# A change to a kernel

A Trainium2 kernel in raw Bass. Each change is traced through the code before it is run; then its result is given, and at the end why.

## The inputs

From the reference program:

~~~python
kernel_name = 'mk_decoder_preln_d1_seqx_r4_e81e9e'
~~~

The reference program's inputs, by name, type and shape:

~~~text
x: float32 [16, 256, 256]
ctx_1024: float32 [16, 256, 256]
L0_attn_W_qkv: float32 [16, 256, 48]
L0_attn_W_out: float32 [16, 16, 256]
L0_xattn_ifgate_w: float32 [16, 768]
L0_xattn_ifgate_b: float32 [16]
L0_xattn_outnorm_w: float32 [256]
L0_ffn_router_w: float32 [256, 8]
L0_ffn_router_b: float32 [8]
L0_ffn_expert_up: float32 [8, 1024, 256]
L0_ffn_expert_down: float32 [8, 256, 1024]
~~~

## The kernel

This version passes the check below. Parts that the changes do not touch are left out, as marked.

~~~python
import numpy as np
import concourse.bass as bass
from concourse import mybir
from contextlib import ExitStack
F32 = mybir.dt.float32
BF = mybir.dt.bfloat16
I32 = mybir.dt.int32
ALU = mybir.AluOpType
ACT = mybir.ActivationFunctionType
AX = mybir.AxisListType
B, S, D = 16, 256, 256
NT = B * 2
NH = 16
MH = 8
E = 8
TOK = B * S
NTILE = 71
REG = TOK + 128
XROWS = E * REG + (NTILE - TOK * 2 // 128) * 128
ROW = 260
NEG = -1.0e30
KF1 = 3
NQ = 3
LAG = 9
EARLY = 16
TBATCH = 9
ONES = float(np.array([0x3F803F80], np.uint32).view(np.float32)[0])
C_ID, C_MASK, C_U, C_SEL, C_M0, C_M1, C_TOK, C_EK, C_J, C_DUMP, C_RB, C_S0, C_IN, C_DN, C_END = (
    0, 128, 256, 384, 416, 417, 418, 450, 458, 529, 530, 538, 540, 544, 552)
class Signal:
    def __init__(self, sem, keys, step=1):
        self.sem = sem
        self.value = {k: step * (i + 1) for i, k in enumerate(keys)}
    def at(self, *key):
        return self.value.get(key, 0)
class Chain:
    def __init__(self, sem):
        self.sem, self.n = sem, 0
    def up(self):
        self.n += 1
        return 1
class Waits:
    def __init__(self, e):
        self.e, self.have = e, {}
    def wait_ge(self, sem, n):
        if n > self.have.get(id(sem), 0):
            self.have[id(sem)] = n
            self.e.wait_ge(sem, n)
def ok(b):
    return 0 <= b < B
# ... lines 51 to 207 left out
def of(steps, kind):
    return [s[1:] for s in steps if s[0] == kind]
def build(nc, x, ctx_in, ctx_t, wqkv, wout, wg, bg, gain, wr, br, wup, wdn, cst, out):
    xs = nc.dram_tensor("xs_scr", (XROWS, ROW), F32, kind="Internal").ap()
    osc = nc.dram_tensor("o_scr", (B, D * S), F32, kind="Internal").ap()
    qsc = nc.dram_tensor("q_scr", (B, 128, 2048), BF, kind="Internal").ap()
    gsc = nc.dram_tensor("g_scr", (9, 128, 256), BF, kind="Internal").ap()
    st = ExitStack()
    with st:
        def sb(name, shape, dt, c=st):
            return c.enter_context(nc.sbuf_tensor(name, shape, dt))
        def sem(name):
            return st.enter_context(nc.semaphore(name))
        def sig(name, keys, step=1):
            return Signal(sem(name), keys, step)
        pairs = [st.enter_context(nc.psum_tensor(f"pair{i}", [128, 2, 512], F32)) for i in range(4)]
        banks = [pairs[i // 2][:, i % 2, :] for i in range(8)]
        XB = sb("XB", [128, NT, ROW], F32)
        WU = sb("WU", [128, E * 4096], BF)
        CF = sb("CF", [128, C_END], F32)
# ... lines 228 to 234 left out
        WR = sb("WR", [128, 2, 8], F32)
        BG = sb("BG", [128, 24], F32)
        EM = sb("EM", [128, 2, 128], F32)
        GN = sb("GN", [128, 2], F32)
        dsel = sb("dsel", [128, 2, 32], F32)
        stat = sb("stat", [128, 2, 2, 6], F32)
        LS = sb("LS", [128, 4, 2, 5], F32)
        STG = sb("STG", [128, 2, 512], F32)
        idf = CF[:, C_ID:C_ID + 128]
# ... lines 244 to 246 left out
        def xb(b):
            return XB[:, 2 * b:2 * b + 2, 0:256]
# ... lines 249 to 251 left out
        RBie = sb("RBie", [128, EARLY], I32)
        t8ie = sb("t8ie", [128, E], I32)
        PMe = sb("PMe", [128, E], F32)
# ... lines 255 to 257 left out
        K = sb("K", [128, NQ, 2, 2, 256], F32, ca)
        Q = sb("Q", [128, NQ, 2, 256], F32, ca)
        Mp = sb("Mp", [128, 2, 2, 4, 32], BF, ca)
        MT = sb("MT", [128, 2, 256], BF, ca)
# ... lines 262 to 271 left out
        QN = sb("QN", [128, 2, 256], F32, ca)
        CnT = sb("CnT", [128, 2, 256], F32, ca)
        SPL = sb("SPL", [128, 2, 2048], BF, ca)
        Gq = sb("Gq", [128, 512], F32, ca)
        G = Gq[:, :].rearrange("p (k t c) -> p k t c", k=2, t=2)
# ... lines 277 to 280 left out
        MM = sb("MM", [64, 256], F32, ca)
# ... lines 282 to 285 left out
        PT = sb("PT", [128, 4, 2048], F32, ca)
        WQf = PT[:, 0, 0:1536].rearrange("p (k c) -> p k c", k=2)
        WO = OTs[:, 0:2, :]
# ... lines 289 to 293 left out
        LR = sb("LR", [128, 2, 3, 2, 256], BF, cl)
        CX = sb("CX", [128, 2, 2, 256], F32, cl)
        Q1 = sb("Q1", [128, 3072], BF, cl)
        cl.close()
        NX, NY, NF = 8, 3, NTILE - EARLY
        Hh = sb("Hh", [128, 2, 1024], BF)
        Hl = sb("Hl", [128, 2, 1024], BF)
        XTs = sb("XTs", [128, 2, 2, 2, 128], BF)
        yt = sb("yt", [128, 2, 256], F32)
        ix = sb("ix", [128, NX, 2], F32)
        TE = sb("TE", [128, NF], F32)
        TEi = sb("TEi", [128, NF], I32)
        RBi = sb("RBi", [128, NF], I32)
        RB = sb("RB", [128, NF], F32)
        t8 = sb("t8", [128, 8, E], F32)
        t8i = sb("t8i", [128, E], I32)
        cni = sb("cni", [128, E], I32)
        te8 = sb("te8", [128, 67, E], F32)[:, 0:NF, :]
        spare = sb("spare", [128, 168], F32)
        WD = sb("WD", [128, E * 4096], BF)
        WDO = [*range(5), *range(8, 32), *range(5, 8)]
        QS = (WD[:, 5120:8192], Q1[:, :])
        QB = [q[:, 0:2048].rearrange("p (a h k c) -> p a h k c", a=2, h=2, k=2) for q in QS]
        QC = [q[:, 2048:3072].rearrange("p (h k c) -> p h k c", h=2, k=2) for q in QS]
        cb = ExitStack()
        OB = sb("OB", [128, 512], F32)
# ... lines 320 to 322 left out
        hh = sb("hh", [128, 2, 256], F32)
        x3T = sb("x3T", [128, 2, 256], F32)
        SD = sb("SD", [128, 3, 4, 256], F32, cb)
        cb.close()
        XS = XB[:, 0:NX, :]
        Yf = XB[:, NX:NX + NY, 0:256]
        Hf = sb("Hf", [128, 2, 1024], F32)
        steps = list(attn_steps())
        bsteps = list(mlstm_steps())
        dvc, poc = Chain(sem("dve_chain")), Chain(sem("pool_chain"))
        l_c, l_w, l_wo, l_wg, l_z = sem("l_c"), (sem("l_w0"), sem("l_w1")), sem("l_wo"), sem("l_wg"), sem("l_z")
        l_x = [sem(f"l_x{i}") for i in range(4)]
        XPARTS = ((0, 2), (2, 4), (4, 16), (16, 32))
        def x_lane(b):
            return l_x[next(i for i, (t0, t1) in enumerate(XPARTS) if t0 <= 2 * b < t1)]
# ... lines 338 to 342 left out
        def chunk(c):
            dst, src, width = (WU, wup, 128) if c < 32 else (WD, wdn, 256)
            k = c if c < 32 else WDO[c - 32]
            v = dst[:, 1024 * k:1024 * k + 1024].rearrange("p (a h w) -> p a h w", h=2, w=width)
            return src[:, 512 * k:512 * k + 512], v[:, :, 0, :], v[:, :, 1, :], STG[:, c % 2, :].rearrange("p (a w) -> p a w", w=width)
        lns = [s[:2] for s in steps + bsteps if s[0] in ("A0s", "A6s", "B5s")]
        LNK = {k: i % 4 for i, k in enumerate(lns)}
# ... lines 350 to 379 left out
        def pair_of(*user):
            return pairs[place[user] % 4]
        def pair_free(w, *user):
            if place[user] >= 4:
                released(w, *users[place[user] - 4])
        def pair_left(w, k):
            released(w, *[u for i, u in enumerate(users) if i % 4 == k][-1])
# ... lines 387 to 416 left out
        def spl(b):
            return SPL[:, b % 2, :].rearrange("p (s h k c) -> p s h k c", s=2, h=2, k=2)
        def blk(n):
            return PT[:, n % 4, :]
        def high(t):
            return t.bitcast(BF).rearrange("p (c h) -> p c h", h=2)[:, :, 1]
# ... lines 423 to 429 left out
        UN = {u: i for i, u in enumerate(us)}
# ... lines 431 to 437 left out
        t_eb, t_ci, t_rb, l_ze = sem("t_eb"), sem("t_ci"), sem("t_rb"), sem("l_ze")
        tiles = [(j,) for j in range(NTILE)]
        halves = [(j, k) for j in range(NTILE) for k in range(2)]
        l_xs = [sem(f"l_xs{k}") for k in range(NX)]
        l_y = [sem(f"l_y{k}") for k in range(NY)]
        fT, fxh, fxl, fw, fdn, fy1, fy = (sig(n, tiles) for n in ("fT", "fxh", "fxl", "fw", "fdn", "fy1", "fy"))
        upm, gel, hhi, hlo = (sig(n, halves) for n in ("upm", "gel", "hhi", "hlo"))
        xtb, yb = banks[0], (banks[1], banks[4])
        parts = 8 * NTILE + LAG
        within = len(of(bsteps, "moe")) - 1
        def upb(j, k):
            return banks[2 + k] if j < EARLY or j % 2 == 0 else banks[5 + k]
        def upb_before(j):
            return j - 1 if j <= EARLY else j - 2
        def table(first, last, j):
            return first[:, j:j + 1] if j < EARLY else last[:, j - EARLY:j - EARLY + 1]
        def xs_at(j):
            return 16 * (j // NX + 1)
        def y_at(j):
            return 16 * (j // NY + 1)
        ZS, ZD = pairs[0], pairs[1]
        ob, den, tb = banks[4], banks[5], banks[6]
        sums = banks[7][:, 0:32].rearrange("p (t c) -> p t c", t=2)
        cnt = banks[7][:, 96:136]
        ISQ = float(1.0 / (32.0 ** 0.5))
# ... lines 463 to 484 left out
        def gate_rows(q):
            return slice(64 * q, 64 * q + 64)
        def lgp(b):
            c = 32 + 32 * (b // 2 % 2)
            return banks[7][:, c:c + 32]
        RV = CF[:, C_MASK + 64:C_MASK + 64 + 224].rearrange("p (k t c) -> p k t c", k=7, c=8)
        LG, PR, EQ, KY, O1, O2, TOT = (RV[:, k] for k in range(7))
        WV = WGf[:, :, :].rearrange("p a c -> p (a c)")
        MX, SM, KM, W2 = (WV[:, 32 + 4 * k:36 + 4 * k] for k in range(4))
        SS = WV[:, 48:56].rearrange("p (k t) -> p k t", k=2)
        CNT = WV[:, 56:64]
        MB = WV[:, 80:96].bitcast(BF)
        SLI = WV[:, 96:112].bitcast(I32).rearrange("p (r k t) -> p r k t", r=2, k=2)
        ek = CF[:, C_EK:C_EK + 8].rearrange("p (a c) -> p a c", a=1).broadcast_to([128, 4, E])
        def bt(v):
            return v.rearrange("p (t a) -> p t a", a=1).broadcast_to([128, 4, E])
# ... lines 501 to 650 left out
        def tensor_gates(e, w, kind, q, ps):
            if kind == "GT":
                w.wait_ge(g_act.sem, g_act.at("tanh", q))
                for k in range(2):
                    for tt in range(2):
                        t = e.transpose(ps[0:64, 256 * k + 128 * tt:256 * k + 128 * tt + 128], G[:, k, tt, gate_rows(q)], idf)
            else:
                w.wait_ge(g_act.sem, g_act.at("em", q))
                for tt in range(2):
                    t = e.transpose(ps[:, 64 * tt:64 * tt + 64], cs_[:, 128 * tt:128 * tt + 128], idf[0:64, 0:64])
            t.then_inc(g_pe.sem, 1)
# ... lines 662 to 675 left out
        def odd_to(b):
            return b if b % 2 else b - 1
        def heads(u):
            if u < 2:
                return ((u, 0, 0, 0, 256),)
            return ((0, 1, 0, 128, 128), (1, 1, 128, 128, 128))
# ... lines 682 to 808 left out
        def tensor_moe(e, w):
            def transposes(j):
                w.wait_ge(l_xs[j % NX], xs_at(j))
                w.wait_ge(fxl.sem, fxl.at(j - 1))
                for dk in range(2):
                    t = e.transpose(xtb[:, 256 * (j % 2) + 128 * dk:256 * (j % 2) + 128 * dk + 128], XS[:, j % NX, 128 * dk:128 * dk + 128], idf)
                t.then_inc(fT.sem, 1)
            reg = {}
            hands = [e.alloc_register(f"te{k}") for k in range(16)]
            def load8(j):
                if j % 8:
                    return {}
                w.wait_ge(t_eb if j < EARLY else t_rb, 1)
                n = min(8, NTILE - j)
                own = hands[j % 16:j % 16 + n]
                e.reg_load(own, TEie[0:1, j:j + n] if j < EARLY else TEi[0:1, j - EARLY:j - EARLY + n])
                return {j + k: e.snap(own[k], min_val=0, max_val=7) for k in range(n)}
            def part(g):
                if g < 0:
                    w.wait_ge(sd_.sem, sd_.at(B - 1, 2))
                    transposes(0)
                    w.wait_ge(w_lo, 64)
                    return
                j, fm = divmod(g, 8)
                if j < NTILE:
                    r = j % 2
                    if fm == 0:
                        w.wait_ge(fxl.sem, fxl.at(j))
                        reg.update(load8(j))
                    k = fm // 4
                    if fm % 4 == 0:
                        w.wait_ge(gel.sem, gel.at(upb_before(j), k))
                    n = 0
                    for dk in range(2):
                        for hw, hx in ((0, 0), (0, 1), (1, 0)):
                            off = 512 * fm + 256 * dk + 128 * hw
                            t = e.matmul(upb(j, k)[:, 128 * (fm % 4):128 * (fm % 4) + 128], WU[:, bass.ds(reg[j] * 4096 + off, 128)],
                                         XTs[:, r, hx, dk, :], start=n == 0, stop=n == 5)
                            n += 1
                    if fm % 4 == 3:
                        t.then_inc(upm.sem, 1)
                if g >= LAG:
                    i, fk = divmod(g - LAG, 8)
                    r = i % 2
                    w.wait_ge(hlo.sem, hlo.at(i, fk // 4))
                    if fk == 0:
                        w.wait_ge(ob_.sem, ob_.at(B - 1))
                        w.wait_ge(fy.sem, fy.at(i - 2))
                        w.wait_ge(fy1.sem, fy1.at(i - 2))
                    hsl = slice(128 * fk, 128 * fk + 128)
                    e.matmul(yb[r][:, 0:512], Hh[:, r, hsl], WD[:, bass.ds(reg[i] * 4096 + 512 * fk, 512)], start=fk == 0, stop=False,
                             skip_group_check=True)
                    t = e.matmul(yb[r][:, 0:256], Hl[:, r, hsl], WD[:, bass.ds(reg[i] * 4096 + 512 * fk, 256)], start=False, stop=fk == 7,
                                 skip_group_check=True)
                    if fk == 7:
                        t.then_inc(fdn.sem, 1)
                if fm == KF1 and j + 1 < NTILE:
                    transposes(j + 1)
            return part
        def ln_stats(e, w, kind, b):
# ... lines 869 to 875 left out
            for tt in range(2):
                e.bn_stats(stat[:, k % 2, tt, 0:6], src[:, tt, :]).then_inc(dvc.sem, dvc.up())
            w.wait_ge(dvc.sem, dvc.n)
            for tt in range(2):
                e.bn_aggr(mv[:, tt, 0:2], stat[:, k % 2, tt, 0:6]).then_inc(dvc.sem, dvc.up())
            w.wait_ge(dvc.sem, dvc.n)
            e.tensor_scalar(mv[:, :, 2], mv[:, :, 1], 1e-5, None, ALU.add).then_inc(var.sem, 1)
        def vector_setup(e, w):
            w.wait_ge(l_c, 16)
            e.tensor_copy(idb[:, :], idf)
            e.tensor_copy(mkb[:, :], CF[:, C_MASK:C_MASK + 128])
            e.tensor_copy(sel[:, :, :], CF[:, C_S0:C_S0 + 2].rearrange("p (a c) -> p a c", c=1).broadcast_to([128, 2, 128]))
            e.tensor_copy(Ub[:, :], CF[:, C_U:C_U + 128]).then_inc(cbf, 1)
        QKV = (slice(0, 512), slice(512, 768))
# ... lines 890 to 973 left out
        def vector_gate_sums(e, w, m, ps):
            w.wait_ge(gate.sem, gate.at(m))
            e.tensor_tensor(G[:, :, :, 8 * m:8 * m + 8], ps.rearrange("p (t k h) -> p k t h", t=2, k=2),
                            BG[:, 0:16].rearrange("p (k a h) -> p k a h", k=2, a=1).broadcast_to([128, 2, 2, 8]), ALU.add).then_inc(ga_.sem, 1)
# ... lines 978 to 990 left out
        def vector_gate_ends(e, w, q, ps):
            w.wait_ge(g_pe.sem, g_pe.at("emT", q))
            e.tensor_scalar(EM[:, :, gate_rows(q)], ps[:, 0:128].rearrange("p (t c) -> p t c", t=2), 5e-5, None, ALU.add).then_inc(g_dve.sem, 1)
# ... lines 994 to 1011 left out
            def link(t):
                t.then_inc(dvc.sem, dvc.up())
                w.wait_ge(dvc.sem, dvc.n)
# ... lines 1015 to 1111 left out
        def over(v, n):
            return v.rearrange("p (a c) -> p a c", a=1).broadcast_to([128, n, E])
        def tile_nos(j, n):
            return CF[:, C_J + j:C_J + j + n].rearrange("p (j a) -> p j a", a=1).broadcast_to([128, n, E])
        def vector_first(e, w, link):
# ... lines 1117 to 1131 left out
            e.tensor_copy(TEie[:, :], TEe[:, :])
            e.tensor_copy(RBie[:, :], RBe[:, :]).then_inc(t_eb, 1)
        def vector_tables(e, w, link, n):
            if n == 0:
                e.tensor_copy(cni[:, :], CNT).then_inc(t_ci, 1)
                link(e.tensor_tensor(t8[:, 1, :], CNT, CF[:, C_RB:C_RB + 8], ALU.subtract))
                e.tensor_copy(t8[:, 5, :], PMe[:, :])
                link(e.tensor_scalar(t8i[:, :], t8[:, 1, :], 63.5, 1.0 / 128.0, ALU.add, ALU.mult))
                e.tensor_copy(t8[:, 2, :], t8i[:, :])
                link(e.tensor_tensor(t8[:, 5, 1:8], PMe[:, 1:8], PMe[:, 0:7], ALU.subtract))
                e.tensor_scalar(t8[:, 6, :], t8[:, 5, :], -128.0, None, ALU.mult)
                link(e.tensor_tensor(t8[:, 2, :], t8[:, 2, :], t8[:, 5, :], ALU.subtract))
                e.scalar_tensor_tensor(t8[:, 6, 0:7], t8[:, 5, 1:8], 128.0, t8[:, 6, 0:7], ALU.mult, ALU.add)
            elif n == 1:
                e.tensor_tensor_scan(t8[:, 4, :], t8[:, 2, :], t8[:, 2, :], 0.0, ALU.add, ALU.max)
                link(e.tensor_scalar(t8[:, 3, :], t8[:, 2, :], -128.0, float(REG), ALU.mult, ALU.add))
                e.tensor_scalar(t8[:, 7, :], t8[:, 5, :], 128.0, None, ALU.mult)
                link(e.tensor_tensor(te8[:, :, :], over(t8[:, 4, :], NF), tile_nos(0, NF), ALU.is_le))
                e.tensor_tensor(t8[:, 3, :], t8[:, 3, :], t8[:, 6, :], ALU.add)
                link(e.tensor_reduce(TE[:, :], te8[:, :, :], AX.X, ALU.add))
                e.tensor_scalar(TE[:, :], TE[:, :], 7.0, None, ALU.min)
            else:
                link(e.tensor_tensor(te8[:, :, :], te8[:, :, :], over(t8[:, 3, :], NF), ALU.mult))
                e.tensor_copy(TEi[:, :], TE[:, :])
                link(e.tensor_reduce(RB[:, :], te8[:, :, :], AX.X, ALU.add))
                link(e.scalar_tensor_tensor(RB[:, :], CF[:, C_J:C_J + NF], 128.0, RB[:, :], ALU.mult, ALU.add))
                e.tensor_scalar(RBi[:, :], RB[:, :], t8[:, 7, 0:1], None, ALU.add).then_inc(t_rb, 1)
        def vector_moe(e, w):
            def low(j):
                r = j % 2
                w.wait_ge(fxh.sem, fxh.at(j))
                e.tensor_tensor(XTs[:, r, 1, :, :], xtb[:, 256 * r:256 * r + 256].rearrange("p (k c) -> p k c", k=2), XTs[:, r, 0, :, :],
                                ALU.subtract).then_inc(fxl.sem, 1)
            def part(g):
                if g < 0:
                    low(0)
                    return
                j, fm = divmod(g, 8)
                if j < NTILE and fm % 4 == 3:
                    r, k = j % 2, fm // 4
                    hs = slice(512 * k, 512 * k + 512)
                    w.wait_ge(gel.sem, gel.at(j, k))
                    w.wait_ge(fdn.sem, fdn.at(j - 2))
                    e.tensor_copy(Hh[:, r, hs], Hf[:, r, hs]).then_inc(hhi.sem, 1)
                    w.wait_ge(hhi.sem, hhi.at(j, k))
                    e.tensor_tensor(Hl[:, r, hs], Hf[:, r, hs], Hh[:, r, hs], ALU.subtract).then_inc(hlo.sem, 1)
                if g >= LAG and (g - LAG) % 8 == 7:
                    i = (g - LAG) // 8
                    r = i % 2
                    w.wait_ge(fy1.sem, fy1.at(i))
                    if i >= NY:
                        w.wait_ge(l_y[i % NY], y_at(i - NY))
                    e.scalar_tensor_tensor(Yf[:, i % NY, :], yb[r][:, 0:256], ix[:, i % NX, 1:2], yt[:, r, :], ALU.mult, ALU.add).then_inc(fy.sem, 1)
                if fm == KF1 and j + 1 < NTILE:
                    low(j + 1)
            return part
        def scaled(e, k, src, dst):
            for tt in range(2):
                t = e.activation(dst[:, tt, :], src[:, tt, :], ACT.Identity, bias=LS[:, k, tt, 4:5], scale=LS[:, k, tt, 3:4])
            return t
        def scalar_attn(e, w):
            for kind, b, P in steps:
                if kind == "weights" and b < 2:
                    w.wait_ge(l_w[b], 16)
                    e.activation(WQh[:, :, QKV[b]], WQf[:, :, QKV[b]], ACT.Copy).then_inc(wqh, 1)
                elif kind == "A0n":
                    w.wait_ge(rstd.sem, rstd.at("A0s", b))
# ... lines 1199 to 1265 left out
        def scalar_context(e, w, b):
            w.wait_ge(l_cx, 16 * (b + 1))
            w.wait_ge(l_sp[b % 2], 16 * (b // 2))
            w.wait_ge(gate.sem, gate.at(b - 2))
            e.activation(spl(b)[:, 1, 0, :, :], CnT[:, :, :], ACT.Copy).then_inc(ch_.sem, 1)
        def scalar_norm2(e, w, b):
            w.wait_ge(rstd.sem, rstd.at("A6s", b))
            w.wait_ge(qT.sem, qT.at(b - 1))
            scaled(e, LNK["A6s", b], xb(b), QN).then_inc(qn_.sem, 1)
        def scalar_queries(e, w, m, ps):
            w.wait_ge(qT.sem, qT.at(m))
            w.wait_ge(l_sp[m % 2], 16 * (m // 2))
            w.wait_ge(gate.sem, gate.at(m - 2))
            e.activation(spl(m)[:, 0, 0, :, :], ps.rearrange("p (k c) -> p k c", k=2), ACT.Copy).then_inc(qnh.sem, 1)
# ... lines 1280 to 1326 left out
        def scalar_moe(e, w):
            def high(j):
                r = j % 2
                w.wait_ge(fT.sem, fT.at(j))
                w.wait_ge(upm.sem, upm.at(j - 2, 1))
                e.activation(XTs[:, r, 0, :, :], xtb[:, 256 * r:256 * r + 256].rearrange("p (k c) -> p k c", k=2), ACT.Copy).then_inc(fxh.sem, 1)
            def part(g):
                if g < 0:
                    high(0)
                    return
                j, fm = divmod(g, 8)
                if j < NTILE and fm % 4 == 3:
                    r, k = j % 2, fm // 4
                    hs = slice(512 * k, 512 * k + 512)
                    w.wait_ge(upm.sem, upm.at(j, k))
                    w.wait_ge(hlo.sem, hlo.at(j - 2, k))
                    e.activation(Hf[:, r, hs], upb(j, k), ACT.Gelu).then_inc(gel.sem, 1)
                if g >= LAG and (g - LAG) % 8 == 7:
                    i = (g - LAG) // 8
                    r = i % 2
                    w.wait_ge(fdn.sem, fdn.at(i))
                    w.wait_ge(fw.sem, fw.at(i))
                    w.wait_ge(fy.sem, fy.at(i - 2))
                    e.activation(yt[:, r, :], yb[r][:, 256:512], ACT.Copy, scale=ix[:, i % NX, 1:2]).then_inc(fy1.sem, 1)
                if fm == KF1 and j + 1 < NTILE:
                    high(j + 1)
            return part
        def rstds(e, w, kind, b):
            mv = LS[:, LNK[kind, b], :, :]
            w.wait_ge(var.sem, var.at(kind, b))
            w.wait_ge(p_init.sem, p_init.at("half"))
            e.tensor_tensor(mv[:, :, 3], mv[:, :, 2], mhalf[:, 0:2], ALU.pow).then_inc(poc.sem, poc.up())
            w.wait_ge(poc.sem, poc.n)
            for tt in range(2):
                t = e.tensor_scalar(mv[:, tt, 4:5], mv[:, tt, 0:1], mv[:, tt, 3:4], -1.0, ALU.mult, ALU.mult)
            t.then_inc(rstd.sem, 1)
        def pool_split(e, w, c):
            _, hi, lo, s = chunk(c)
            w.wait_ge(l_st[c % 2], 16 * (c // 2 + 1))
            e.tensor_copy(hi, s).then_inc(poc.sem, poc.up())
            w.wait_ge(poc.sem, poc.n)
            e.tensor_tensor(lo, s, hi, ALU.subtract).then_inc(w_lo, 1)
        def gpsimd_attn(e, w):
            e.memset(mhalf[:, :], -0.5).then_inc(p_init.sem, 1)
            e.memset(Vp[:, :, :, :], 0.0).then_inc(poc.sem, poc.up())
            e.memset(Mp[:, :, :, :], 0.0).then_inc(p_init.sem, 1)
            w.wait_ge(poc.sem, poc.n)
# ... lines 1374 to 1379 left out
            def causal(v, n, done):
                dg = v.rearrange("p (g c) -> p g c", g=n)[:, :, 0:128]
                e.affine_select(out=dg, in_=dg, pattern=[[0, n], [1, 128]], compare_op=ALU.is_ge, fill=0.0, base=0,
                                channel_multiplier=-1).then_inc(done.sem, 1)
# ... lines 1384 to 1408 left out
        def pool_context(e, w, b):
            w.wait_ge(ch_.sem, ch_.at(b))
            e.tensor_tensor(spl(b)[:, 1, 1, :, :], CnT[:, :, :], spl(b)[:, 1, 0, :, :], ALU.subtract).then_inc(cl_.sem, 1)
        def gpsimd_mlstm(e, w, experts):
            for kind, b, u in bsteps:
                if kind == "split":
                    _, hi, lo, s = chunk(b)
                    w.wait_ge(w_hi, b - 31)
                    e.tensor_tensor(lo, s, hi, ALU.subtract).then_inc(w_lo, 1)
                elif kind == "B4p":
                    w.wait_ge(ms_.sem, ms_.at(b))
# ... lines 1420 to 1426 left out
                elif kind == "sc":
# ... lines 1428 to 1430 left out
                    e.indirect_dma_start(
                        out=xs, out_offset=bass.IndirectOffsetOnAxis(ap=SLI[:, m % 2, k, tt:tt + 1], axis=0), in_=XB[:, 4 * m + tt, :],
                        in_offset=None, bounds_check=XROWS - 1, oob_is_err=True).then_inc(l_sc[n % 4], 16)
                elif kind == "moe":
                    experts(b)
        def gpsimd_moe(e, w):
            def weights(j):
                q = j % NX
                w.wait_ge(t_eb if j < EARLY else t_rb, 1)
                w.wait_ge(l_xs[q], xs_at(j))
                w.wait_ge(fT.sem, fT.at(min(j, 1)))
                w.wait_ge(fy.sem, fy.at(j - NX))
                e.tensor_scalar(ix[:, q, 0:1], XS[:, q, 259:260], table(TEe, TE, j), XS[:, q, 258:259], ALU.is_equal, ALU.mult).then_inc(poc.sem, poc.up())
                w.wait_ge(poc.sem, poc.n)
                e.tensor_tensor(ix[:, q, 1:2], ix[:, q, 0:1], XS[:, q, 257:258], ALU.add).then_inc(fw.sem, 1)
            def part(g):
                if g < 0:
                    weights(0)
                    return
                j, fm = divmod(g, 8)
                if g >= LAG and (g - LAG) % 8 == 7:
                    i = (g - LAG) // 8
                    w.wait_ge(fy.sem, fy.at(i))
                    if i:
                        w.wait_ge(l_y[(i - 1) % NY], y_at(i - 1))
                    e.indirect_dma_start(
                        out=out, out_offset=bass.IndirectOffsetOnAxis(ap=XS[:, i % NX, 256:257].bitcast(I32), axis=0), in_=Yf[:, i % NY, :],
                        in_offset=None, bounds_check=TOK + 127, oob_is_err=True, compute_op=ALU.add).then_inc(l_y[i % NY], 16)
                if fm == KF1 and j + 1 < NTILE:
                    weights(j + 1)
            return part
        def load_chunk(e, w, c):
            src, _, _, _ = chunk(c)
            if c >= 2:
                w.wait_ge(w_lo, c - 1)
            e.dma_start(STG[:, c % 2, :], src).then_inc(l_st[c % 2], 16)
        def contexts_t(e, w, b):
            w.wait_ge(ch_.sem, ch_.at(b - 1))
            w.wait_ge(cl_.sem, cl_.at(b - 1))
            e.dma_start(CnT[:, :, :], ctx_t[b]).then_inc(l_cx, 16)
        def queries_out(e, w, m):
            w.wait_ge(cl_.sem, cl_.at(m))
            w.wait_ge(qnl.sem, qnl.at(m))
            e.dma_start(qsc[m], SPL[:, m % 2, :]).then_inc(l_sp[m % 2], 16)
        def sync_attn(e, w):
            def load_x(i):
                t0, t1 = XPARTS[i]
                e.dma_start(XB[:, t0:t1, 0:256], xv[:, t0:t1, :]).then_inc(l_x[i], 16)
            e.dma_start(CF[:, :], cst).then_inc(l_c, 16)
            load_x(0)
            e.dma_start(WQf[:, :, 0:512], wqkv[:, :, 0:512]).then_inc(l_w[0], 16)
# ... lines 1482 to 1524 left out
        def merged(e, w, b):
            w.wait_ge(l_o, 32 * (b + 1))
            w.wait_ge(mT.sem, mT.at(b - 2))
            e.dma_start(Mm[:, b % 2, :, :], osc[b, :].rearrange("(k p s) -> p k s", p=128, s=256)).then_inc(l_m[b % 2], 16)
        def gates_out(e, w, q):
            w.wait_ge(g_dve.sem, g_dve.at("pp", q))
            for k in range(2):
                e.dma_start(gsc[6 * k:6 * k + 3, gate_rows(q), :].rearrange("k p c -> p k c"), pp[:, 3 * k:3 * k + 3, :]).then_inc(l_g, 16)
        def contexts(e, w, b):
            w.wait_ge(t2m.sem, t2m.at(B - 1, 1))
            w.wait_ge(pvb.sem, pvb.at(b - 2, 2))
            e.dma_start(CX[:, b % 2, :, :], ctx_in[b].rearrange("(t p) d -> p t d", p=128)).then_inc(l_cb[b % 2], 16)
        def queries(e, w, b):
            r = b % 2
            w.wait_ge(s_.sem, s_.at(b - 2, 2))
            w.wait_ge(qb_z, min(b, 1) + 1)
            w.wait_ge(l_sp[r], 16 * (b // 2 + 1))
            e.dma_start(QC[r].rearrange("p h k c -> p (h k c)"), qsc[b, :, 1024:2048]).then_inc(l_q[r], 16)
            for j in range(4):
                e.dma_start(QB[r][32 * j:32 * j + 32, j % 2, :, :, :].rearrange("p h k c -> p (h k c)"),
                            qsc[b, 32 * j:32 * j + 32, 0:1024]).then_inc(l_q[r], 16)
        def decays(e, w, b):
            r = b % 2
            w.wait_ge(d_.sem, d_.at(b - 2, 2))
            w.wait_ge(lr_z, 1)
            w.wait_ge(l_on, 48)
            w.wait_ge(l_g, 32 * (b // 8 + 1))
            for j in range(4):
                hv = gsc[:, 8 * b:8 * b + 8, :].rearrange("q (k j) c -> q k j c", j=4)[:, :, j, :]
                e.dma_start(LR[32 * j:32 * j + 6, r, 0, :, :], hv[0:6]).then_inc(l_lr[r], 16)
                e.dma_start(LR[32 * j:32 * j + 6, r, 1 + j % 2, :, :], hv[3:9]).then_inc(l_lr[r], 16)
        def sync_mlstm(e, w):
# ... lines 1557 to 1587 left out
            for c in range(E):
                z = e.value_load(cni[0:1, c:c + 1], min_val=REG * c, max_val=REG * c + TOK)
                e.dma_start(xs[bass.ds(z, 128), :], xs[E * REG:E * REG + 128, :]).then_inc(l_ze, 16)
            for k in range(4):
                w.wait_ge(l_sc[k], 16 * 16)
            w.wait_ge(l_ze, 16 * E)
        def tile_rows(e, w, j):
            w.wait_ge(t_eb if j < EARLY else t_rb, 1)
            if j >= NX:
                w.wait_ge(l_y[(j - NX) % NY], y_at(j - NX))
            src = RBie[0:1, j:j + 1] if j < EARLY else RBi[0:1, j - EARLY:j - EARLY + 1]
            row = e.value_load(src, min_val=0, max_val=XROWS - 128)
            e.dma_start(XS[:, j % NX, :], xs[bass.ds(row, 128), :]).then_inc(l_xs[j % NX], 16)
        def sync_moe(e, w):
            for j in range(EARLY, NTILE):
                tile_rows(e, w, j)
            for j in range(NTILE - NY, NTILE):
                w.wait_ge(l_y[j % NY], y_at(j))
        with nc.Block() as block:
            @block.sync
            def _(e):
                w = Waits(e)
                sync_attn(e, w)
                sync_mlstm(e, w)
                sync_moe(e, w)
            @block.gpsimd
            def _(e):
                w = Waits(e)
                gpsimd_attn(e, w)
                experts = gpsimd_moe(e, w)
                gpsimd_mlstm(e, w, experts)
                for g in range(within, parts):
                    experts(g)
                for j in range(NTILE - NY, NTILE):
                    w.wait_ge(l_y[j % NY], y_at(j))
            @block.scalar
            def _(e):
                w = Waits(e)
                scalar_attn(e, w)
                experts = scalar_moe(e, w)
                scalar_mlstm(e, w, experts)
                for g in range(within, parts):
                    experts(g)
            @block.vector
            def _(e):
                w = Waits(e)
                vector_setup(e, w)
                vector_attn(e, w)
                experts = vector_moe(e, w)
                vector_mlstm(e, w, experts)
                for g in range(within, parts):
                    experts(g)
            @block.tensor
            def _(e):
                w = Waits(e)
                tensor_attn(e, w)
                experts = tensor_moe(e, w)
                tensor_mlstm(e, w, experts)
                for g in range(within, parts):
                    experts(g)
_INS = ["x", "ctx", "ctxt", "wqkv", "wout", "wg", "bg", "gain", "wr", "br", "wup", "wdn", "cst"]
def constants():
# ... lines 1650 to 1665 left out
    c[:, C_S0 + 1] = (p % 32 == 2) | (p % 32 == 3)
    c[:, C_TOK:C_TOK + 32] = 128 * np.arange(32)[None, :] + p[:, None]
    c[:, C_EK:C_EK + 8] = 8 - np.arange(8)
    c[:, C_J:C_J + NTILE] = np.arange(NTILE)
    c[:, C_DUMP] = TOK + p
    c[:, C_RB:C_RB + 8] = REG * np.arange(8)
    return c
# ... lines 1673 to 1687 left out
def kernel(**inputs):
    import concourse.bacc as _bacc
    from concourse import mybir as _mybir
    from concourse.bass_utils import run_bass_kernel_spmd as _run
    arrays = layout(inputs)
    nc = _bacc.Bacc("TRN2", target_bir_lowering=False, num_devices=1)
    args = [nc.dram_tensor(n + "_in", arrays[n].shape, F32, kind="ExternalInput").ap() for n in _INS]
    out = nc.dram_tensor("out_d", (TOK + 128, D), F32, kind="ExternalOutput").ap()
    build(nc, *args, out)
    r = _run(nc, [{n + "_in": arrays[n] for n in _INS}], core_ids=[0])
    return r.results[0]["out_d"][:TOK].reshape(B, S, D)
~~~

## The check

Each version is built for the chip and then run in the instruction-level simulator with its race detector on. The run must end, and the outputs must be finite and agree with the reference within bounds. A version can fail by a data race, a semaphore race, a deadlock, NaN or inf, wrong values, a read of memory that it has not written, or a refusal by the build. The simulator fills memory that was never written with NaN and refuses most reads of bytes that still belong to an earlier tile. The race detector takes semaphore waits and drains, with what follows from them, as order. Queue order serves between TensorE's matmuls and transposes, except in the row-tile case below; on another engine it does not order a compute instruction's write after an earlier compute instruction's read, whatever the distance. It also counts as data races, when nothing orders them, two engines on one PSUM bank and 32-partition quadrant, reads included; two matmuls from different row tiles of one tiling mode into one bank and quadrant; and two Pool instructions in which different Q7 cores both read or both write the same 16 partitions, the cores being counted from each operand's start partition. A wait on an engine's compute instruction covers its earlier compute instructions. Most reads of SBUF or PSUM bytes last written under another tensor's name are refused, padding included.

## Change 1, to the kernel above

~~~diff
--- before.py
+++ after.py
@@ -14,9 +14,10 @@
 MH = 8
 E = 8
 TOK = B * S
-NTILE = 71
+NTILE = 68
+PAIRS = range(56, 60)
 REG = TOK + 128
-XROWS = E * REG + (NTILE - TOK * 2 // 128) * 128
+XROWS = E * REG + 128
 ROW = 260
 NEG = -1.0e30
 KF1 = 3
@@ -25,8 +26,8 @@
 EARLY = 16
 TBATCH = 9
 ONES = float(np.array([0x3F803F80], np.uint32).view(np.float32)[0])
-C_ID, C_MASK, C_U, C_SEL, C_M0, C_M1, C_TOK, C_EK, C_J, C_DUMP, C_RB, C_S0, C_IN, C_DN, C_END = (
-    0, 128, 256, 384, 416, 417, 418, 450, 458, 529, 530, 538, 540, 544, 552)
+C_ID, C_MASK, C_U, C_SEL, C_M0, C_M1, C_TOK, C_EK, C_J, C_DUMP, C_RB, C_S0, C_IN, C_DN, C_POS, C_STEP, C_SIDE, C_END = (
+    0, 128, 256, 384, 416, 417, 418, 450, 458, 474, 475, 483, 485, 489, 497, 549, 565, 566)
 class Signal:
     def __init__(self, sem, keys, step=1):
         self.sem = sem
@@ -305,11 +306,12 @@
         TEi = sb("TEi", [128, NF], I32)
         RBi = sb("RBi", [128, NF], I32)
         RB = sb("RB", [128, NF], F32)
-        t8 = sb("t8", [128, 8, E], F32)
-        t8i = sb("t8i", [128, E], I32)
+        t8 = sb("t8", [128, 15, E], F32)
+        t8i = sb("t8i", [128, 2, E], I32)
+        TX = sb("TX", [128, 2, NF], F32)
+        PI = sb("PI", [128, len(PAIRS), 2], I32)
         cni = sb("cni", [128, E], I32)
-        te8 = sb("te8", [128, 67, E], F32)[:, 0:NF, :]
-        spare = sb("spare", [128, 168], F32)
+        spare = sb("spare", [128, 528], F32)
         WD = sb("WD", [128, E * 4096], BF)
         WDO = [*range(5), *range(8, 32), *range(5, 8)]
         QS = (WD[:, 5120:8192], Q1[:, :])
@@ -323,6 +325,7 @@
         hh = sb("hh", [128, 2, 256], F32)
         x3T = sb("x3T", [128, 2, 256], F32)
         SD = sb("SD", [128, 3, 4, 256], F32, cb)
+        te8 = SD[:, 2, :, :].rearrange("p a c -> p (a c)")[:, 0:NF * 2 * E].rearrange("p (j c) -> p j c", c=2 * E)
         cb.close()
         XS = XB[:, 0:NX, :]
         Yf = XB[:, NX:NX + NY, 0:256]
@@ -444,7 +447,14 @@
         upm, gel, hhi, hlo = (sig(n, halves) for n in ("upm", "gel", "hhi", "hlo"))
         xtb, yb = banks[0], (banks[1], banks[4])
         parts = 8 * NTILE + LAG
+        fyt = sig("fyt", [(j,) for j in PAIRS])
+        def turned(g):
+            return (g - LAG - 9) // 8 if g >= LAG and (g - LAG) % 8 == 1 else -1
         within = len(of(bsteps, "moe")) - 1
+        def rows_of(j):
+            if j not in PAIRS:
+                return ((0, 0, 128),)
+            return ((0, 0, 64), (1, 64, 64)) if j < PAIRS[-1] else ((0, 0, 64),)
         def upb(j, k):
             return banks[2 + k] if j < EARLY or j % 2 == 0 else banks[5 + k]
         def upb_before(j):
@@ -452,9 +462,9 @@
         def table(first, last, j):
             return first[:, j:j + 1] if j < EARLY else last[:, j - EARLY:j - EARLY + 1]
         def xs_at(j):
-            return 16 * (j // NX + 1)
+            return 16 * (j // NX + 1) + (16 if j >= PAIRS[0] and j % NX <= PAIRS[-1] % NX else 0)
         def y_at(j):
-            return 16 * (j // NY + 1)
+            return 16 * sum(len(rows_of(i)) for i in range(j % NY, j + 1, NY))
         ZS, ZD = pairs[0], pairs[1]
         ob, den, tb = banks[4], banks[5], banks[6]
         sums = banks[7][:, 0:32].rearrange("p (t c) -> p t c", t=2)
@@ -822,7 +832,14 @@
                 n = min(8, NTILE - j)
                 own = hands[j % 16:j % 16 + n]
                 e.reg_load(own, TEie[0:1, j:j + n] if j < EARLY else TEi[0:1, j - EARLY:j - EARLY + n])
-                return {j + k: e.snap(own[k], min_val=0, max_val=7) for k in range(n)}
+                found = {(j + k, 0): e.snap(own[k], min_val=0, max_val=7) for k in range(n)}
+                if j == PAIRS[0]:
+                    n = len(PAIRS)
+                    own_b = hands[(j + 8) % 16:(j + 8) % 16 + n]
+                    e.reg_load(own_b, TEi[64:65, j - EARLY:j - EARLY + n])
+                    found.update({(j + k, 1): e.snap(own_b[k], min_val=0, max_val=7) for k in range(n)})
+                    found.update({(j + k, 2 + h): e.snap(o[k], min_val=0, max_val=7) for h, o in enumerate((own, own_b)) for k in range(n)})
+                return found
             def part(g):
                 if g < 0:
                     w.wait_ge(sd_.sem, sd_.at(B - 1, 2))
@@ -838,13 +855,14 @@
                     k = fm // 4
                     if fm % 4 == 0:
                         w.wait_ge(gel.sem, gel.at(upb_before(j), k))
-                    n = 0
-                    for dk in range(2):
-                        for hw, hx in ((0, 0), (0, 1), (1, 0)):
-                            off = 512 * fm + 256 * dk + 128 * hw
-                            t = e.matmul(upb(j, k)[:, 128 * (fm % 4):128 * (fm % 4) + 128], WU[:, bass.ds(reg[j] * 4096 + off, 128)],
-                                         XTs[:, r, hx, dk, :], start=n == 0, stop=n == 5)
-                            n += 1
+                    for h, r0, nr in rows_of(j):
+                        n = 0
+                        for dk in range(2):
+                            for hw, hx in ((0, 0), (0, 1), (1, 0)):
+                                off = 512 * fm + 256 * dk + 128 * hw
+                                t = e.matmul(upb(j, k)[:, 128 * (fm % 4) + r0:128 * (fm % 4) + r0 + nr], WU[:, bass.ds(reg[j, h] * 4096 + off, 128)],
+                                             XTs[:, r, hx, dk, r0:r0 + nr], start=n == 0, stop=n == 5)
+                                n += 1
                     if fm % 4 == 3:
                         t.then_inc(upm.sem, 1)
                 if g >= LAG:
@@ -856,12 +874,29 @@
                         w.wait_ge(fy.sem, fy.at(i - 2))
                         w.wait_ge(fy1.sem, fy1.at(i - 2))
                     hsl = slice(128 * fk, 128 * fk + 128)
-                    e.matmul(yb[r][:, 0:512], Hh[:, r, hsl], WD[:, bass.ds(reg[i] * 4096 + 512 * fk, 512)], start=fk == 0, stop=False,
-                             skip_group_check=True)
-                    t = e.matmul(yb[r][:, 0:256], Hl[:, r, hsl], WD[:, bass.ds(reg[i] * 4096 + 512 * fk, 256)], start=False, stop=fk == 7,
+                    if i not in PAIRS:
+                        e.matmul(yb[r][:, 0:512], Hh[:, r, hsl], WD[:, bass.ds(reg[i, 0] * 4096 + 512 * fk, 512)], start=fk == 0, stop=False,
                                  skip_group_check=True)
+                        t = e.matmul(yb[r][:, 0:256], Hl[:, r, hsl], WD[:, bass.ds(reg[i, 0] * 4096 + 512 * fk, 256)], start=False, stop=fk == 7,
+                                     skip_group_check=True)
+                    else:
+                        for h, r0, nr in rows_of(i):
+                            for ob_c in range(2):
+                                n = 0
+                                for hw, hx in ((0, Hh), (0, Hl), (1, Hh)):
+                                    off = 512 * fk + 256 * hw + 128 * ob_c
+                                    t = e.matmul(yb[r][:, 128 * ob_c + r0:128 * ob_c + r0 + nr], WD[:, bass.ds(reg[i, 2 + h] * 4096 + off, 128)],
+                                                 hx[:, r, 128 * fk + r0:128 * fk + r0 + nr], start=fk == 0 and n == 0, stop=fk == 7 and n == 2,
+                                                 skip_group_check=True)
+                                    n += 1
                     if fk == 7:
                         t.then_inc(fdn.sem, 1)
+                i = turned(g)
+                if i in PAIRS:
+                    w.wait_ge(fy1.sem, fy1.at(i))
+                    for ob_c in range(2):
+                        t = e.transpose(yb[i % 2][:, 256 + 128 * ob_c:384 + 128 * ob_c], yt[:, i % 2, 128 * ob_c:128 * ob_c + 128], idf)
+                    t.then_inc(fyt.sem, 1)
                 if fm == KF1 and j + 1 < NTILE:
                     transposes(j + 1)
             return part
@@ -1132,34 +1167,54 @@
             e.tensor_copy(TEie[:, :], TEe[:, :])
             e.tensor_copy(RBie[:, :], RBe[:, :]).then_inc(t_eb, 1)
         def vector_tables(e, w, link, n):
+            flat = t8[:, :, :].rearrange("p k c -> p (k c)")
+            early, sizes, ends, bounds, nxt, held, step = (flat[:, 8 * a:8 * b] for a, b in ((1, 2), (2, 4), (4, 6), (6, 8), (8, 10), (10, 12), (12, 14)))
+            pairs_end, first_row = flat[:, 112:113], flat[:, 113:114]
+            place_ = CF[:, C_POS:C_POS + NF]
+            groups = place_.rearrange("p (j a) -> p j a", a=1).broadcast_to([128, NF, 2 * E])
+            def each_(v):
+                return v.rearrange("p (a c) -> p a c", a=1).broadcast_to([128, NF, 2 * E])
             if n == 0:
                 e.tensor_copy(cni[:, :], CNT).then_inc(t_ci, 1)
-                link(e.tensor_tensor(t8[:, 1, :], CNT, CF[:, C_RB:C_RB + 8], ALU.subtract))
-                e.tensor_copy(t8[:, 5, :], PMe[:, :])
-                link(e.tensor_scalar(t8i[:, :], t8[:, 1, :], 63.5, 1.0 / 128.0, ALU.add, ALU.mult))
-                e.tensor_copy(t8[:, 2, :], t8i[:, :])
-                link(e.tensor_tensor(t8[:, 5, 1:8], PMe[:, 1:8], PMe[:, 0:7], ALU.subtract))
-                e.tensor_scalar(t8[:, 6, :], t8[:, 5, :], -128.0, None, ALU.mult)
-                link(e.tensor_tensor(t8[:, 2, :], t8[:, 2, :], t8[:, 5, :], ALU.subtract))
-                e.scalar_tensor_tensor(t8[:, 6, 0:7], t8[:, 5, 1:8], 128.0, t8[:, 6, 0:7], ALU.mult, ALU.add)
+                e.tensor_copy(early[:, 0:1], PMe[:, 0:1])
+                e.tensor_copy(PI[:, :, :].rearrange("p k h -> p (k h)"), CF[:, C_SIDE:C_SIDE + 1].broadcast_to([128, 2 * len(PAIRS)]))
+                link(e.tensor_tensor(flat[:, 0:8], CNT, CF[:, C_RB:C_RB + 8], ALU.subtract))
+                e.tensor_scalar(t8i[:, 0, :], flat[:, 0:8], -0.5, 1.0 / 128.0, ALU.add, ALU.mult)
+                e.tensor_scalar(t8i[:, 1, :], flat[:, 0:8], 63.5, 1.0 / 128.0, ALU.add, ALU.mult)
+                link(e.tensor_tensor(early[:, 1:8], PMe[:, 1:8], PMe[:, 0:7], ALU.subtract))
+                link(e.tensor_copy(sizes, t8i[:, :, :].rearrange("p k c -> p (k c)")))
+                e.tensor_scalar(held[:, 0:8], sizes[:, 0:8], 128.0, None, ALU.mult)
+                e.tensor_scalar(held[:, 8:16], sizes[:, 0:8], 128.0, None, ALU.mult)
+                link(e.tensor_tensor(sizes[:, 8:16], sizes[:, 8:16], sizes[:, 0:8], ALU.subtract))
+                link(e.tensor_tensor(sizes[:, 0:8], sizes[:, 0:8], early, ALU.subtract))
             elif n == 1:
-                e.tensor_tensor_scan(t8[:, 4, :], t8[:, 2, :], t8[:, 2, :], 0.0, ALU.add, ALU.max)
-                link(e.tensor_scalar(t8[:, 3, :], t8[:, 2, :], -128.0, float(REG), ALU.mult, ALU.add))
-                e.tensor_scalar(t8[:, 7, :], t8[:, 5, :], 128.0, None, ALU.mult)
-                link(e.tensor_tensor(te8[:, :, :], over(t8[:, 4, :], NF), tile_nos(0, NF), ALU.is_le))
-                e.tensor_tensor(t8[:, 3, :], t8[:, 3, :], t8[:, 6, :], ALU.add)
-                link(e.tensor_reduce(TE[:, :], te8[:, :, :], AX.X, ALU.add))
-                e.tensor_scalar(TE[:, :], TE[:, :], 7.0, None, ALU.min)
+                e.tensor_tensor_scan(ends, sizes, sizes, 0.0, ALU.add, ALU.max)
+                e.tensor_scalar(nxt[:, 0:7], early[:, 1:8], 128.0, None, ALU.mult)
+                e.memset(nxt[:, 15:16], 0.0)
+                link(e.tensor_copy(nxt[:, 7:15], held[:, 0:8]))
+                e.tensor_tensor(step, nxt, held, ALU.subtract)
+                link(e.tensor_scalar(pairs_end, ends[:, 7:8], float(NTILE - len(PAIRS) - EARLY), None, ALU.max))
+                e.tensor_scalar(first_row, early[:, 0:1], 128.0, None, ALU.mult)
+                link(e.scalar_tensor_tensor(bounds, ends, pairs_end, ends, ALU.min, ALU.add))
+                e.tensor_tensor(step, step, CF[:, C_STEP:C_STEP + 16], ALU.add)
+                link(e.tensor_tensor(te8, each_(bounds), groups, ALU.is_le))
+                e.tensor_scalar(TX[:, 1, :], place_, bounds[:, 7:8], 64.0, ALU.min, ALU.mult)
+                link(e.tensor_reduce(TE[:, :], te8, AX.X, ALU.add))
             else:
-                link(e.tensor_tensor(te8[:, :, :], te8[:, :, :], over(t8[:, 3, :], NF), ALU.mult))
+                link(e.tensor_tensor(te8, te8, each_(step), ALU.mult))
+                e.tensor_scalar(TX[:, 0, :], TE[:, :], 8.0, -8.0, ALU.is_ge, ALU.mult)
+                link(e.tensor_reduce(RB[:, :], te8, AX.X, ALU.add))
+                e.tensor_tensor(TE[:, :], TE[:, :], TX[:, 0, :], ALU.add)
+                link(e.scalar_tensor_tensor(RB[:, :], RB[:, :], first_row, TX[:, 1, :], ALU.add, ALU.add))
+                link(e.tensor_scalar(TE[:, :], TE[:, :], 7.0, None, ALU.min))
                 e.tensor_copy(TEi[:, :], TE[:, :])
-                link(e.tensor_reduce(RB[:, :], te8[:, :, :], AX.X, ALU.add))
-                link(e.scalar_tensor_tensor(RB[:, :], CF[:, C_J:C_J + NF], 128.0, RB[:, :], ALU.mult, ALU.add))
-                e.tensor_scalar(RBi[:, :], RB[:, :], t8[:, 7, 0:1], None, ALU.add).then_inc(t_rb, 1)
+                e.tensor_copy(RBi[:, :], RB[:, :]).then_inc(t_rb, 1)
         def vector_moe(e, w):
             def low(j):
                 r = j % 2
                 w.wait_ge(fxh.sem, fxh.at(j))
+                for h, r0, nr in rows_of(j) if j in PAIRS else ():
+                    e.tensor_copy(PI[r0:r0 + nr, j - PAIRS[0], h:h + 1], XS[r0:r0 + nr, j % NX, 256:257].bitcast(I32))
                 e.tensor_tensor(XTs[:, r, 1, :, :], xtb[:, 256 * r:256 * r + 256].rearrange("p (k c) -> p k c", k=2), XTs[:, r, 0, :, :],
                                 ALU.subtract).then_inc(fxl.sem, 1)
             def part(g):
@@ -1175,8 +1230,13 @@
                     e.tensor_copy(Hh[:, r, hs], Hf[:, r, hs]).then_inc(hhi.sem, 1)
                     w.wait_ge(hhi.sem, hhi.at(j, k))
                     e.tensor_tensor(Hl[:, r, hs], Hf[:, r, hs], Hh[:, r, hs], ALU.subtract).then_inc(hlo.sem, 1)
-                if g >= LAG and (g - LAG) % 8 == 7:
-                    i = (g - LAG) // 8
+                i = turned(g)
+                if i in PAIRS:
+                    w.wait_ge(fyt.sem, fyt.at(i))
+                    w.wait_ge(l_y[i % NY], y_at(i - NY))
+                    e.tensor_scalar(Yf[:, i % NY, :], yb[i % 2][:, 256:512], ix[:, i % NX, 1:2], None, ALU.mult).then_inc(fy.sem, 1)
+                i = (g - LAG) // 8
+                if g >= LAG and (g - LAG) % 8 == 7 and i not in PAIRS:
                     r = i % 2
                     w.wait_ge(fy1.sem, fy1.at(i))
                     if i >= NY:
@@ -1347,7 +1407,10 @@
                     w.wait_ge(fdn.sem, fdn.at(i))
                     w.wait_ge(fw.sem, fw.at(i))
                     w.wait_ge(fy.sem, fy.at(i - 2))
-                    e.activation(yt[:, r, :], yb[r][:, 256:512], ACT.Copy, scale=ix[:, i % NX, 1:2]).then_inc(fy1.sem, 1)
+                    if i not in PAIRS:
+                        e.activation(yt[:, r, :], yb[r][:, 256:512], ACT.Copy, scale=ix[:, i % NX, 1:2]).then_inc(fy1.sem, 1)
+                    else:
+                        e.activation(yt[:, r, :], yb[r][:, 0:256], ACT.Copy).then_inc(fy1.sem, 1)
                 if fm == KF1 and j + 1 < NTILE:
                     high(j + 1)
             return part
@@ -1434,6 +1497,8 @@
                 elif kind == "moe":
                     experts(b)
         def gpsimd_moe(e, w):
+            def row_nos(i, h):
+                return PI[:, i - PAIRS[0], h:h + 1] if i in PAIRS else XS[:, i % NX, 256:257].bitcast(I32)
             def weights(j):
                 q = j % NX
                 w.wait_ge(t_eb if j < EARLY else t_rb, 1)
@@ -1453,9 +1518,12 @@
                     w.wait_ge(fy.sem, fy.at(i))
                     if i:
                         w.wait_ge(l_y[(i - 1) % NY], y_at(i - 1))
-                    e.indirect_dma_start(
-                        out=out, out_offset=bass.IndirectOffsetOnAxis(ap=XS[:, i % NX, 256:257].bitcast(I32), axis=0), in_=Yf[:, i % NY, :],
-                        in_offset=None, bounds_check=TOK + 127, oob_is_err=True, compute_op=ALU.add).then_inc(l_y[i % NY], 16)
+                    for h, r0, nr in rows_of(i):
+                        if h:
+                            w.wait_ge(l_y[i % NY], y_at(i) - 16)
+                        e.indirect_dma_start(
+                            out=out, out_offset=bass.IndirectOffsetOnAxis(ap=row_nos(i, h), axis=0), in_=Yf[:, i % NY, :], in_offset=None,
+                            bounds_check=TOK + 127, oob_is_err=True, compute_op=ALU.add).then_inc(l_y[i % NY], 16)
                 if fm == KF1 and j + 1 < NTILE:
                     weights(j + 1)
             return part
@@ -1595,9 +1663,14 @@
             w.wait_ge(t_eb if j < EARLY else t_rb, 1)
             if j >= NX:
                 w.wait_ge(l_y[(j - NX) % NY], y_at(j - NX))
-            src = RBie[0:1, j:j + 1] if j < EARLY else RBi[0:1, j - EARLY:j - EARLY + 1]
-            row = e.value_load(src, min_val=0, max_val=XROWS - 128)
-            e.dma_start(XS[:, j % NX, :], xs[bass.ds(row, 128), :]).then_inc(l_xs[j % NX], 16)
+            if j not in PAIRS:
+                src = RBie[0:1, j:j + 1] if j < EARLY else RBi[0:1, j - EARLY:j - EARLY + 1]
+                row = e.value_load(src, min_val=0, max_val=XROWS - 128)
+                e.dma_start(XS[:, j % NX, :], xs[bass.ds(row, 128), :]).then_inc(l_xs[j % NX], 16)
+                return
+            for p in (0, 64):
+                row = e.value_load(RBi[p:p + 1, j - EARLY:j - EARLY + 1], min_val=0, max_val=XROWS - 128)
+                e.dma_start(XS[p:p + 64, j % NX, :], xs[bass.ds(row, 64), :]).then_inc(l_xs[j % NX], 16)
         def sync_moe(e, w):
             for j in range(EARLY, NTILE):
                 tile_rows(e, w, j)
@@ -1666,7 +1739,14 @@
     c[:, C_S0 + 1] = (p % 32 == 2) | (p % 32 == 3)
     c[:, C_TOK:C_TOK + 32] = 128 * np.arange(32)[None, :] + p[:, None]
     c[:, C_EK:C_EK + 8] = 8 - np.arange(8)
-    c[:, C_J:C_J + NTILE] = np.arange(NTILE)
+    c[:, C_J:C_J + EARLY] = np.arange(EARLY)
+    full = [j for j in range(EARLY, NTILE) if j not in PAIRS]
+    for n, j in enumerate(full + list(PAIRS)):
+        c[:, C_POS + j - EARLY] = 2 * n
+        c[64:, C_POS + j - EARLY] += j in PAIRS
+    c[:, C_STEP:C_STEP + 16] = REG
+    c[:, C_STEP + 7] = -7 * REG
+    c[:, C_SIDE] = TOK + 64 + p % 64
     c[:, C_DUMP] = TOK + p
     c[:, C_RB:C_RB + 8] = REG * np.arange(8)
     return c
~~~

### Trace

1. The diff in order.
- Constants: `NTILE` 68, `PAIRS` 56..59, `XROWS = E*REG + 128`. CF grows from 552 to 566 columns, with `C_POS`, `C_STEP` and `C_SIDE`.
- SBUF: t8 has 15 rows, t8i 2, TX and PI are new, te8 becomes a view of SD slot 2, spare is 528.
- Bookkeeping: `fyt`, `turned`, `rows_of`, `xs_at`, `y_at`.
- TensorE: registers at partition 64, up matmuls by half, down matmuls for pairs with the output transposed, then transposes into columns 256:512 of yb.
- Vector: new tables, PI copies, fy for pairs from the transposed half.
- Scalar: fy1 for pairs copies columns 0:256.
- Pool: one scatter per half.
- Sync: two 64-row loads per pair tile.
- `constants`: fills the new columns.

2. CF offsets: 458+16=474, 475, 483, 485, 489, 497, then 497+52=549, 565 and 566. C_J keeps only 16 entries, and the printed late tables no longer read it. vector_first is partly left out.

3. Space. NF goes 55 to 52. In 32-byte units the four NF tables stay 224 bytes each. Before: 256+32+32+2144+672=3136. After: t8 480, t8i 64, TX 416, PI 32, cni 32, spare 2112, again 3136. WD therefore keeps its place relative to Hh. CF adds 64 bytes in those units; the full total cannot be formed.

4. Does te8 in SD collide with Hf? SD is 3 x 4096 bytes and Hf is 8192, laid from the start of SD after `cb.close()`. Slot 2 lies above Hf. te8 needs 52*16=832 of 1024 words. The mLSTM uses of slot 2, and the calls of vector_tables, are in left-out lines.

5. Do the tables cover all work? `(n-0.5)/128` rounded gives full tiles (n=64 gives 0, n=65 gives 1); `(n+63.5)/128` gives the ceiling. The difference is 1 for a remainder of 1..64. Capacity is positions 0..102. With 64 full tiles, 48 are late: 96 plus at most 7 halves is 103. With 67 full, 51 late: 102+1=103. With 63 full and 8 halves: min(55,48)+55=103. All fit, even though tile 59 has only one half.

6. Rows. Each boundary adds `nxt - held + REG`. For full expert e this leaves 128*early_e + REG*e + 128*(n - earlier sizes). Step 7 adds -7*REG and 128*full_0, so the halves begin at 128*full_0. Past all 16 bounds the row is 8*REG, within the new XROWS. TE of 8..15 drops by 8, and 16 becomes 8 then 7.

7. Vector dependencies in the tables. `held` is computed before `sizes[:, 0:8]` is reduced, with a link between. `pairs_end` is linked before `bounds`; TX[1] and the TE reduce follow linked bounds and te8. `TE += TX[0]` sits behind the linked RB reduce. RBi copies a linked RB, and t_rb covers the earlier TEi copy. Flat slices 8..96, step 96..112 and the scalars at 112 and 113 are disjoint and below 120.

8. Loads. Slot 0 has seven loads (112) before tile 56, then 32: 144 = xs_at(56). Tile 64: 160 = 16*9+16. Slots 4..7 gain nothing. Tile 59 issues both loads too. Only full totals are awaited, so two DMAs on one semaphore are not read midway.

9. Scatter. PI starts at TOK+64+p%64, and `low` writes the real rows of each half. Template rows reach at most TOK+63 inside a half, so indices in one DMA are distinct. The halves may share a token, but the second waits `y_at(i) - 16`. PI copies precede fxl, and fy follows on Vector before Pool reads PI. l_xs reaches Vector through fT and fxh.

10. Registers. At j=56 `own` is hands[8:16] and `own_b` is hands[0:4], which held tiles 48..51; the down step is at tile 54 by then. At j=64 hands[0:4] are reloaded when down is at 62, past the pairs.

11. Deadlock? For tile 56, fy1 comes at LAG+8*56+7; the transpose and fy come two parts later. Pool stalls at part +7 until fy, but weights for later tiles come after, and nothing by part +9 needs them. Down tile 58 starts at part +16. fy order runs 55 (+7), 56 (+9), ..., 59 at 8*60+1, then 60 at 8*60+7: monotone. The cycle does not form.

12. Up matmuls by half: each column group takes its six matmuls together, `start=n == 0, stop=n == 5`. A later start clears only bits of finished groups, and data stays. Tile 59 leaves columns 64..127 of each block as older finite data.

13. Down matmuls for pairs: does each group keep its sum across fk? Flags are `start=fk == 0 and n == 0`, with loops h, ob_c, then n, all inside one fk. For tile 56, r=0, all four groups share bank yb[0]: columns 0:64, 128:192, 64:128, 192:256, on all 128 partitions.
- fk=0, (h 0, ob_c 0): start, then two adds in 0:64.
- fk=0, (h 0, ob_c 1): another start on the same bank.
The Trainium skill's PSUM page says a first_mm matmul clears the written bits of the whole 2 KiB bank over its quadrants, and the next matmul without it overwrites where the bit is clear.
- Two more starts follow for h=1.
After fk=0 only 192:256 has its bits set.
- fk=1, 0:64, n=0, start False: the bit is clear, so the fk=0 partial sum is overwritten. n=1,2 add, and fk 2..7 add.
Three of the four groups lose hidden block 0, one eighth of the contraction. `skip_group_check=True` leaves no complaint there.

14. Tile 59: two groups, and the first loses fk=0. The former form had a single start covering 0:512, so it had no such loss.

15. Does it reach real rows? Pair tiles are used when late fulls plus halves pass 48. Eight experts sharing 8192 rows with about half the remainders small give some 64 fulls and several halves, so normally yes. The values are finite and scattered to real tokens with compute_op add. A missing eighth of the hidden units is far above the error that the bf16 hi/lo split is meant to hold.

16. Handover of yb for pairs: Scalar reads 0:256, fy1; TensorE writes 256:512, fyt; Vector reads, fy; the next start on this bank waits fy(i-2). No bank conflict.

17. Weighing: loads, scatter, registers and tables close. The certain fault is the repeated start in one bank with groups left open across fk. It raises no error and drops partial sums in finite numbers. Forecast: the run ends and the outputs differ from the reference. What remains uncertain is how strict the bound is for the few rows affected.

Verdict before the run: it gives wrong values (chance of passing: 8 in 100).

### Result

The version passed the check.

## Why change 1 passed

A near version failed with a data race:

~~~text
RaceCondition: Serialization hazard (Pool instruction with Q7 core 4 reading SBUF partitions 64-79 then Pool instruction with Q7 core 0 reading SBUF partitions 64-79): the earlier instruction completes at semaphore $226 >= 288 and engine Pool has only waited for $226 >= 272 when the current instruction issues; two Q7 cores both reading, or both writing, the same 16 SBUF partitions at the same time can corrupt data and hang the Pool engine (seen on trn2 hardware). Make the Pool engine wait for the earlier instruction's completion before it issues the current one.
Earlier instruction:
[cut]
~~~

From that version to this one:

~~~diff
--- before.py
+++ after.py
@@ -1214,4 +1214,6 @@
                 r = j % 2
                 w.wait_ge(fxh.sem, fxh.at(j))
+                for h, r0, nr in rows_of(j) if j in PAIRS else ():
+                    e.tensor_copy(PI[r0:r0 + nr, j - PAIRS[0], h:h + 1], XS[r0:r0 + nr, j % NX, 256:257].bitcast(I32))
                 e.tensor_tensor(XTs[:, r, 1, :, :], xtb[:, 256 * r:256 * r + 256].rearrange("p (k c) -> p k c", k=2), XTs[:, r, 0, :, :],
                                 ALU.subtract).then_inc(fxl.sem, 1)
@@ -1505,7 +1507,4 @@
                 w.wait_ge(fy.sem, fy.at(j - NX))
                 e.tensor_scalar(ix[:, q, 0:1], XS[:, q, 259:260], table(TEe, TE, j), XS[:, q, 258:259], ALU.is_equal, ALU.mult).then_inc(poc.sem, poc.up())
-                for h, r0, nr in rows_of(j) if j in PAIRS else ():
-                    w.wait_ge(poc.sem, poc.n)
-                    e.tensor_copy(PI[r0:r0 + nr, j - PAIRS[0], h:h + 1], XS[r0:r0 + nr, q, 256:257].bitcast(I32)).then_inc(poc.sem, poc.up())
                 w.wait_ge(poc.sem, poc.n)
                 e.tensor_tensor(ix[:, q, 1:2], ix[:, q, 0:1], XS[:, q, 257:258], ALU.add).then_inc(fw.sem, 1)
~~~

The place that could most easily break is the copy of row numbers for partitions 64 to 127. In the near version it ran on Pool as `PI[r0:r0 + nr, ...]`. With `r0` = 64, its core 0 reads partitions 64-79.

The message pairs that with an earlier Pool instruction whose core 4 reads them. The pair is likely tile 53's scatter and `weights(56)`. The scatter is issued at part 440 and brings lane 2 to 16*18 = 288. The copy is issued at part 443, when Pool has waited only for `y_at(50)` = 272. `w.wait_ge(poc.sem, poc.n)` covers the compute chain, not the scatter.

The deciding rule comes from the message: Pool must wait before two cores read the same 16 partitions.

In this version Vector makes the copies in `low`. XS is ready through l_xs, fT and fxh. The later `fy` increment on Vector, awaited before the scatter, covers PI. The printed expert code on Pool now uses operands from partition 0, `row_nos` included, so its cores match.

The repeated `start=fk == 0 and n == 0` did not fail the check. Whether its bit model or the size of the error let it through is not shown. By the Trainium skill's PSUM page, three of four groups (one of two for tile 59) would still lose fk=0 on a chip (not run).

The trace in hindsight. Steps 13 and 15 led to the wrong forecast. Step 13 applied the whole-bank clear to `start=fk == 0 and n == 0`. That follows from the PSUM page and remains a concern for the chip in the passing version.

Steps 15 and 17 turned it into an expected failure of the check: "far above the error that the bf16 hi/lo split is meant to hold". It assumed the check's bound and clearing rule without evidence. It also did not size the effect. `rows_of` gives at most seven halves of 64 rows, 448 of 8192 routed rows. By step 13's reading they lose one eighth of the contraction in three of four column groups, and in one of two for tile 59. The printed code could show that size, but not that the bound admits it.

Step 9 ordered the PI copies through fy but never asked why they stand on Vector. No step compared start partitions on Pool. `rows_of` gives a half at 64, while the scatter's offsets start at 0; that contrast was readable in the code.

To carry over. When a tile is split at partition 64, check each Pool operand's start partition against earlier Pool work, scatters included, and find the wait or explicit drain that covers that work; a wait on the compute chain does not cover a scatter. Keep a chip rule on written bits apart from a forecast of a tolerance check, and size the rows affected first.
